# Deeper ring for the bf16 operand pieces using borrowed exp-buffer space, reordered query-stack loads, and one DMA for the minus-max rows

A Trainium2 kernel in raw Bass, reviewed for correctness before it was run.

## The reference

~~~python
import numpy as np
import jax
import jax.numpy as jnp
def _softmax(x, axis=-1):
    return jax.nn.softmax(x, axis=axis)
def _gelu(x):
    return jax.nn.gelu(x, approximate=True)
def _silu(x):
    return jax.nn.silu(x)
def _sigmoid(x):
    return jax.nn.sigmoid(x)
def _layernorm(x, axis=-1, eps=1e-05):
    m = jnp.mean(x, axis=axis, keepdims=True)
    v = jnp.var(x, axis=axis, keepdims=True)
    return (x - m) / jnp.sqrt(v + eps)
def _scatter_add(tgt, idx, src, axis=0):
    return tgt.at[idx].add(src)
def _segment_sum(src, seg, n):
    return jax.ops.segment_sum(src, seg, n)
kernel_name = 'mk_decoder_postln_d1_seqx_r4_e23420'
def setup_inputs(seed: int=0):
    np.random.seed(seed)
    _w = jnp.asarray
    def _rec_inputs():
        import jax
        import jax.numpy as jnp
        _rk = jax.random.key(seed)
        x = -0.0002928 + 1 * jax.random.normal(jax.random.fold_in(_rk, 1), (4, 1024, 256), jnp.float32)
        _lenS = 1024 - jax.random.randint(jax.random.fold_in(_rk, 7), (4,), 0, max(1, 1024 // 4) + 1, jnp.int32)
        _lenS2 = 154 - jax.random.randint(jax.random.fold_in(_rk, 8), (4,), 0, max(1, 154 // 4) + 1, jnp.int32)
        _ctx_1024P = jax.random.normal(jax.random.fold_in(_rk, 11), (4, 16, 256), jnp.float32)
        _ctx_1024c = jax.random.dirichlet(jax.random.fold_in(_rk, 511), 0.3 * jnp.ones((16,), jnp.float32), (4, 154))
        _ctx_1024t = jnp.einsum('bsk,bkd->bsd', _ctx_1024c, _ctx_1024P)
        _ctx_1024t = _ctx_1024t * jax.lax.rsqrt(jnp.mean(jnp.square(_ctx_1024t)) + 1e-12) * 0.953939
        ctx_1024 = -1.39393e-06 + 0.999914 * (_ctx_1024t + 0.3 * jax.random.normal(jax.random.fold_in(_rk, 611), (4, 154, 256), jnp.float32))
        _validS = jnp.arange(1024)[None, :] < _lenS[:, None]
        _validS2 = jnp.arange(154)[None, :] < _lenS2[:, None]
        _causal = jnp.tril(jnp.ones((1024, 1024), dtype=bool))
        mask_BxSxS2_if1 = jnp.where(jnp.ones((4, 1024, 154), dtype=bool), 1, 0).astype(jnp.int32)
        return (x, ctx_1024, mask_BxSxS2_if1)
    x, ctx_1024, mask_BxSxS2_if1 = _rec_inputs()
    def _L0_attn_setup():
        import jax, jax.numpy as jnp
        import numpy as np
        NUM_HEAD = 16
        D_Q = 128
        D_KV = 128
        ROPE_BASE = 10000.0
        def _cos_sin(seq_len, dim):
            pos = jnp.arange(seq_len, dtype=jnp.float32)[:, None]
            ids = jnp.arange(dim // 2, dtype=jnp.float32)
            theta = ROPE_BASE ** (-2.0 * ids) / (dim // 2)
            r = pos * theta[None, :]
            return (jnp.cos(r), jnp.sin(r))
        def _rope(x, cos, sin):
            b, s, d = x.shape
            xv = x.reshape(b, s, d // 2, 2)
            x0, x1 = (xv[..., 0], xv[..., 1])
            out = jnp.stack([x0 * cos - x1 * sin, x1 * cos + x0 * sin], axis=-1)
            return out.reshape(b, s, d)
        key = jax.random.key(seed)
        ks = jax.random.split(key, 10)
        d_model, d_q, d_kv = (256, D_Q, D_KV)
        b, s = (2, 512)
        w = lambda k, i, o: jax.random.normal(k, (i, o), dtype=jnp.float32) * 0.02
        return {'x': jax.random.normal(ks[0], (b, s, d_model), dtype=jnp.float32), 'Wd_q_w': w(ks[1], d_model, d_q), 'Wd_q_b': jnp.zeros((d_q,), jnp.float32), 'Wu_q_w': w(ks[2], d_q, d_model), 'Wu_q_b': jnp.zeros((d_model,), jnp.float32), 'Wq_r_w': w(ks[3], d_q, d_model), 'Wq_r_b': jnp.zeros((d_model,), jnp.float32), 'Wk_r_w': w(ks[4], d_model, d_model), 'Wk_r_b': jnp.zeros((d_model,), jnp.float32), 'Wd_kv_w': w(ks[5], d_model, d_kv), 'Wd_kv_b': jnp.zeros((d_kv,), jnp.float32), 'Wu_k_w': w(ks[6], d_kv, d_model), 'Wu_k_b': jnp.zeros((d_model,), jnp.float32), 'Wu_v_w': w(ks[7], d_kv, d_model), 'Wu_v_b': jnp.zeros((d_model,), jnp.float32), 'Wo_w': w(ks[8], d_model, d_model), 'Wo_b': jnp.zeros((d_model,), jnp.float32)}
    _L0_attn_all = _L0_attn_setup()
    _L0_attn_in = {k: v for k, v in _L0_attn_all.items() if k in ('Wd_q_w', 'Wd_q_b', 'Wu_q_w', 'Wu_q_b', 'Wq_r_w', 'Wq_r_b', 'Wk_r_w', 'Wk_r_b', 'Wd_kv_w', 'Wd_kv_b', 'Wu_k_w', 'Wu_k_b', 'Wu_v_w', 'Wu_v_b', 'Wo_w', 'Wo_b')}
    del _L0_attn_all
    def _L0_xattn_setup():
        import jax, jax.numpy as jnp
        import numpy as np
        HEAD_NUM = 16
        D_MODEL = 256
        NEG = -1000000000.0
        key = jax.random.key(seed)
        ks = jax.random.split(key, 12)
        B, S, D = (2, 512, D_MODEL)
        inp = {'query': jax.random.normal(ks[0], (B, S, D), jnp.float32), 'key': jax.random.normal(ks[1], (B, S, D), jnp.float32), 'value': jax.random.normal(ks[2], (B, S, D), jnp.float32), 'mask': jnp.ones((B, S, S), jnp.int32)}
        scale = 1.0 / np.sqrt(D)
        for i in range(4):
            inp[f'W{i}'] = jax.random.normal(ks[3 + i], (D, D), jnp.float32) * scale
            inp[f'b{i}'] = jnp.zeros((D,), jnp.float32)
        return inp
    _L0_xattn_all = _L0_xattn_setup()
    _L0_xattn_in = {k: v for k, v in _L0_xattn_all.items() if k in ('W0', 'b0', 'W1', 'b1', 'W2', 'b2', 'W3', 'b3')}
    del _L0_xattn_all
    def _L0_ffn_setup():
        import jax, jax.numpy as jnp
        import numpy as np
        N_EXPERT_CAPACITY = 2
        key = jax.random.key(seed)
        k1, k2, k3, k4 = jax.random.split(key, 4)
        B, S, D, E, F = (8, 256, 256, 8, 512)
        x = jax.random.normal(k1, (B, S, D), dtype=jnp.float32)
        choice_w = jax.random.uniform(k2, (E, D), dtype=jnp.float32, minval=-1.0, maxval=1.0) * (1.0 / np.sqrt(D))
        w1 = jax.random.uniform(k3, (E, D, F), dtype=jnp.float32, minval=-1.0, maxval=1.0) * (1.0 / np.sqrt(D))
        w2 = jax.random.uniform(k4, (E, F, D), dtype=jnp.float32, minval=-1.0, maxval=1.0) * (1.0 / np.sqrt(F))
        return {'x': x, 'choice_w': choice_w, 'w1': w1, 'w2': w2}
    _L0_ffn_all = _L0_ffn_setup()
    _L0_ffn_in = {k: v for k, v in _L0_ffn_all.items() if k in ('choice_w', 'w1', 'w2')}
    del _L0_ffn_all
    return {'x': x, 'ctx_1024': ctx_1024, 'mask_BxSxS2_if1': mask_BxSxS2_if1, 'L0_attn_Wd_q_w': _L0_attn_in['Wd_q_w'], 'L0_attn_Wd_q_b': _L0_attn_in['Wd_q_b'], 'L0_attn_Wu_q_w': _L0_attn_in['Wu_q_w'], 'L0_attn_Wu_q_b': _L0_attn_in['Wu_q_b'], 'L0_attn_Wq_r_w': _L0_attn_in['Wq_r_w'], 'L0_attn_Wq_r_b': _L0_attn_in['Wq_r_b'], 'L0_attn_Wk_r_w': _L0_attn_in['Wk_r_w'], 'L0_attn_Wk_r_b': _L0_attn_in['Wk_r_b'], 'L0_attn_Wd_kv_w': _L0_attn_in['Wd_kv_w'], 'L0_attn_Wd_kv_b': _L0_attn_in['Wd_kv_b'], 'L0_attn_Wu_k_w': _L0_attn_in['Wu_k_w'], 'L0_attn_Wu_k_b': _L0_attn_in['Wu_k_b'], 'L0_attn_Wu_v_w': _L0_attn_in['Wu_v_w'], 'L0_attn_Wu_v_b': _L0_attn_in['Wu_v_b'], 'L0_attn_Wo_w': _L0_attn_in['Wo_w'], 'L0_attn_Wo_b': _L0_attn_in['Wo_b'], 'L0_xattn_W0': _L0_xattn_in['W0'], 'L0_xattn_b0': _L0_xattn_in['b0'], 'L0_xattn_W1': _L0_xattn_in['W1'], 'L0_xattn_b1': _L0_xattn_in['b1'], 'L0_xattn_W2': _L0_xattn_in['W2'], 'L0_xattn_b2': _L0_xattn_in['b2'], 'L0_xattn_W3': _L0_xattn_in['W3'], 'L0_xattn_b3': _L0_xattn_in['b3'], 'L0_ffn_choice_w': _L0_ffn_in['choice_w'], 'L0_ffn_w1': _L0_ffn_in['w1'], 'L0_ffn_w2': _L0_ffn_in['w2']}
def reference(x, ctx_1024, mask_BxSxS2_if1, L0_attn_Wd_q_w, L0_attn_Wd_q_b, L0_attn_Wu_q_w, L0_attn_Wu_q_b, L0_attn_Wq_r_w, L0_attn_Wq_r_b, L0_attn_Wk_r_w, L0_attn_Wk_r_b, L0_attn_Wd_kv_w, L0_attn_Wd_kv_b, L0_attn_Wu_k_w, L0_attn_Wu_k_b, L0_attn_Wu_v_w, L0_attn_Wu_v_b, L0_attn_Wo_w, L0_attn_Wo_b, L0_xattn_W0, L0_xattn_b0, L0_xattn_W1, L0_xattn_b1, L0_xattn_W2, L0_xattn_b2, L0_xattn_W3, L0_xattn_b3, L0_ffn_choice_w, L0_ffn_w1, L0_ffn_w2):
    import jax
    import jax.numpy as jnp
    def _L0_attn_ref(x, Wd_q_w, Wd_q_b, Wu_q_w, Wu_q_b, Wq_r_w, Wq_r_b, Wk_r_w, Wk_r_b, Wd_kv_w, Wd_kv_b, Wu_k_w, Wu_k_b, Wu_v_w, Wu_v_b, Wo_w, Wo_b):
        import jax, jax.numpy as jnp
        import numpy as np
        NUM_HEAD = 16
        D_Q = 128
        D_KV = 128
        ROPE_BASE = 10000.0
        def _cos_sin(seq_len, dim):
            pos = jnp.arange(seq_len, dtype=jnp.float32)[:, None]
            ids = jnp.arange(dim // 2, dtype=jnp.float32)
            theta = ROPE_BASE ** (-2.0 * ids) / (dim // 2)
            r = pos * theta[None, :]
            return (jnp.cos(r), jnp.sin(r))
        def _rope(x, cos, sin):
            b, s, d = x.shape
            xv = x.reshape(b, s, d // 2, 2)
            x0, x1 = (xv[..., 0], xv[..., 1])
            out = jnp.stack([x0 * cos - x1 * sin, x1 * cos + x0 * sin], axis=-1)
            return out.reshape(b, s, d)
        b, s, d_model = x.shape
        h = NUM_HEAD
        hd = d_model // h
        scale = jnp.sqrt(jnp.float32(h + D_KV + D_Q))
        def heads(t):
            return t.reshape(b, s, h, hd).transpose(0, 2, 1, 3)
        cos, sin = _cos_sin(s, d_model)
        ct_q = x @ Wd_q_w + Wd_q_b
        qt_c = heads(ct_q @ Wu_q_w + Wu_q_b)
        qt_r = heads(_rope(ct_q @ Wq_r_w + Wq_r_b, cos, sin))
        query = qt_c + qt_r
        ct_kv = x @ Wd_kv_w + Wd_kv_b
        kt_c = heads(ct_kv @ Wu_k_w + Wu_k_b)
        kt_r = heads(_rope(x @ Wk_r_w + Wk_r_b, cos, sin))
        key = kt_c + kt_r
        value = heads(ct_kv @ Wu_v_w + Wu_v_b)
        attn = jnp.einsum('bhqd,bhkd->bhqk', query, key) / scale
        attn = jax.nn.softmax(attn, axis=-1)
        out = jnp.einsum('bhqk,bhkd->bhqd', attn, value)
        out = out.transpose(0, 2, 1, 3).reshape(b, s, d_model)
        return out @ Wo_w + Wo_b
    def _L0_xattn_ref(query, key, value, mask, W0, b0, W1, b1, W2, b2, W3, b3):
        import jax, jax.numpy as jnp
        import numpy as np
        HEAD_NUM = 16
        D_MODEL = 256
        NEG = -1000000000.0
        B, Sq, D = query.shape
        Sk = key.shape[1]
        H, dk = (HEAD_NUM, D // HEAD_NUM)
        q = (query @ W0.T + b0).reshape(B, Sq, H, dk).transpose(0, 2, 1, 3)
        k = (key @ W1.T + b1).reshape(B, Sk, H, dk).transpose(0, 2, 1, 3)
        v = (value @ W2.T + b2).reshape(B, Sk, H, dk).transpose(0, 2, 1, 3)
        scores = jnp.einsum('bhqd,bhkd->bhqk', q, k) / jnp.sqrt(jnp.float32(dk))
        scores = jnp.where(mask[:, None, :, :] == 0, NEG, scores)
        p_attn = jax.nn.softmax(scores, axis=-1)
        x = jnp.einsum('bhqk,bhkd->bhqd', p_attn, v)
        x = x.transpose(0, 2, 1, 3).reshape(B, Sq, D)
        return x @ W3.T + b3
    def _L0_ffn_ref(x, choice_w, w1, w2):
        import jax, jax.numpy as jnp
        import numpy as np
        N_EXPERT_CAPACITY = 2
        B, S, D = x.shape
        E = choice_w.shape[0]
        k = S * N_EXPERT_CAPACITY // E
        probs = jax.nn.softmax(jnp.einsum('bsd,ed->bse', x, choice_w), axis=-1)
        G, I = jax.lax.top_k(jnp.swapaxes(probs, -1, -2), k)
        x_in = jnp.take_along_axis(x[:, None, :, :], I[..., None], axis=2)
        h = jax.nn.silu(jnp.einsum('bekd,edf->bekf', x_in, w1))
        x_mlp = jnp.einsum('bekf,efd->bekd', h, w2)
        b_idx = jnp.arange(B)[:, None, None]
        out = jnp.zeros_like(x).at[b_idx, I].add(G[..., None] * x_mlp)
        return out
    x = _layernorm(x + _L0_attn_ref(x, L0_attn_Wd_q_w, L0_attn_Wd_q_b, L0_attn_Wu_q_w, L0_attn_Wu_q_b, L0_attn_Wq_r_w, L0_attn_Wq_r_b, L0_attn_Wk_r_w, L0_attn_Wk_r_b, L0_attn_Wd_kv_w, L0_attn_Wd_kv_b, L0_attn_Wu_k_w, L0_attn_Wu_k_b, L0_attn_Wu_v_w, L0_attn_Wu_v_b, L0_attn_Wo_w, L0_attn_Wo_b), axis=-1)
    x = _layernorm(x + _L0_xattn_ref(x, ctx_1024, ctx_1024, mask_BxSxS2_if1, L0_xattn_W0, L0_xattn_b0, L0_xattn_W1, L0_xattn_b1, L0_xattn_W2, L0_xattn_b2, L0_xattn_W3, L0_xattn_b3), axis=-1)
    x = _layernorm(x + _L0_ffn_ref(x, L0_ffn_choice_w, L0_ffn_w1, L0_ffn_w2), axis=-1)
    return x
_drawn_inputs = setup_inputs
def setup_inputs(seed=0):
    import zlib
    import numpy as np
    out = dict(_drawn_inputs(seed))
    spreads = {'L0_attn_Wd_q_b': (0.0, 0.8),
     'L0_attn_Wu_q_b': (0.0, 0.8),
     'L0_attn_Wq_r_b': (0.0, 0.8),
     'L0_attn_Wk_r_b': (0.0, 2.0),
     'L0_attn_Wd_kv_b': (0.0, 0.8),
     'L0_attn_Wu_k_b': (0.0, 2.0),
     'L0_attn_Wu_v_b': (0.0, 0.281),
     'L0_attn_Wo_b': (0.0, 0.1),
     'L0_xattn_b0': (0.0, 0.381),
     'L0_xattn_b1': (0.0, 2.0),
     'L0_xattn_b2': (0.0, 0.1),
     'L0_xattn_b3': (0.0, 0.1)}
    factors = {'L0_attn_Wd_q_w': 8.0,
     'L0_attn_Wu_q_w': 8.0,
     'L0_attn_Wq_r_w': 8.0,
     'L0_attn_Wk_r_w': 8.0,
     'L0_attn_Wd_kv_w': 8.0,
     'L0_attn_Wu_k_w': 8.0,
     'L0_attn_Wu_v_w': 8.0}
    for name, (base, spread) in spreads.items():
        noise = np.random.default_rng([zlib.crc32(name.encode()), seed]).standard_normal(out[name].shape)
        drawn = base * np.exp(spread * noise) if base else spread * noise
        out[name] = jnp.asarray(drawn.astype(out[name].dtype))
    for name, factor in factors.items():
        out[name] = (out[name] * factor).astype(out[name].dtype)
    return out
~~~

## The kernel before

This version passed the check below.

Parts that the change does not touch are left out, as marked.

~~~python
from contextlib import ExitStack
import numpy as np
import concourse.bass as bass
from concourse import mybir
F32 = mybir.dt.float32
BF16 = mybir.dt.bfloat16
I32 = mybir.dt.int32
U32 = mybir.dt.uint32
ALU = mybir.AluOpType
ACT = mybir.ActivationFunctionType
AX = mybir.AxisListType
P = 128
B, S, D = 4, 1024, 256
H = 16
HD = D // H
SK = 154
SKR = SK - P
T = S // P
C = D // P
N = 512
HALVES = S // N
LAT = 128
E, F = 8, 512
CAP = S * 2 // E
EPS = 1e-5
TERMS = [(0, 0), (0, 1), (0, 2), (1, 0), (1, 1), (2, 0)]
KQ = HD * len(TERMS)
KM = KQ + 3
MASKED = -float(2 ** 120)
SCALE_SELF = float(1.0 / np.sqrt(np.float32(H + LAT + LAT)))
SCALE_CROSS = float(1.0 / np.sqrt(np.float32(HD)))
G = 2
TILES = G * HALVES
NG = H // G
V32 = 32
VD = HD + 1
VROW = H * VD + V32 - VD
LATENTS = [("ctq", "A")] * 2 + [("ctkv", "A")] * 2
OPERANDS = [("q", "D")] * 8 + [("k", "D")] * 8 + [("v", "D")] * 4
CONTEXT = [("kx", "A"), ("vx", "D"), ("vxr", "D")]
FRONT = LATENTS + OPERANDS + CONTEXT
OUT_SELF = [("o", "D")] * T + [("oT", "DA"[n % 2]) for n in range(4)] + [("y", "D")] * 4
INTO_CROSS = [("x1T", "A")] * 4 + [("qx", "A")] * 4
OUT_CROSS = [("ox", "D")] * T + [("oxT", "DA"[n % 2]) for n in range(4)] + [("yx", "D")] * 4
ROUTING = [("x2T", "DA"[n % 2]) for n in range(4)] + [("lg", "D")]
class Plan:
    def __init__(self, *stages):
        self.items = sum(stages, [])
        self.start = sum(([sum(map(len, stages[:n]))] * len(stage) for n, stage in enumerate(stages)), [])
        self.around = sum(([4 if n else 8] * len(stage) for n, stage in enumerate(stages)), [])
    def nth(self, name, n=0):
        return [i for i, (item, _) in enumerate(self.items) if item == name][n]
    def taken(self, engine, upto):
        return sum(e == engine for _, e in self.items[:upto])
FIRST = Plan(FRONT)
EACH = Plan(OUT_SELF + LATENTS + INTO_CROSS + OPERANDS, OUT_CROSS + CONTEXT + ROUTING)
LAST = Plan(OUT_SELF + INTO_CROSS, OUT_CROSS + ROUTING)
class Place:
    def __init__(self, plan, b=0):
        self.plan, self.b, self.nth, self.waited = plan, b, plan.nth, {}
    def made(self, upto):
        before = 0 if self.plan is FIRST else self.b * len(EACH.items) + len(FRONT)
        return before + (upto + START)
    def taken(self, engine, upto):
        ahead = 10 ** 6
        before = (0 if self.plan is FIRST
                  else self.b * EACH.taken(engine, ahead) + FIRST.taken(engine, ahead))
        return before + (self.plan.taken(engine, upto) + START)
    def bank(self, idx):
        around = self.plan.around[idx]
        return 8 - around + (idx - self.plan.start[idx]) % around
    def piece(self, i):
        name, n = (("q", 4 * (i // 2) + 2 + i % 2) if i < 4 else ("k", 4 * (i // 2 - 2) + 2 + i % 2) if i < 8
                   else ("kx", 0) if i == 8 else ("qx", i - 9))
        return self.nth(name, n)
PIECES = 13
RING = 4
PIECES_OF = [len([n for n in range(i, PIECES, RING) if n != 8]) for i in range(RING)]
SM_SELF, SM_CROSS = H * T, H * 2
ST_SELF, ST_CROSS = NG * HALVES * T * G, NG * (TILES + 1)
LAG = 3
EMPTIED = 5
RING_P = 8
AV_BANK = 7
def burst_end(av, st_group):
    return av + min(TILES, st_group - av % st_group) - 1
def schedule(sm_group, st_group, lead, turn):
    order, av, sm = [], 0, 0
    for k in range((NG + 1) * st_group + lead):
        while sm < NG * sm_group and sm * st_group < (k + 1) * sm_group:
            order.append(("smax", sm))
            sm += 1
        if k >= st_group + turn and (k - turn) % st_group == 0 and (k - turn) // st_group <= NG:
            order.append(("turn", (k - turn) // st_group - 1))
        st = k - st_group - lead
# ... lines 96 to 98 left out
        if last <= st - LAG:
            order += [("av", n) for n in range(av, last + 1)]
            av = last + 1
    return order + [("av", n) for n in range(av, NG * st_group)]
def score_banks(order):
    last_max = max(n for n, (what, _) in enumerate(order) if what in ("smax", "ahead"))
    held, free = {}, [4, 5, 6]
    banks, before = {}, {}
    for n, (what, unit) in enumerate(order):
        if what in ("st", "turn"):
            if n > last_max and len(free) == 3 and order[last_max][0] == "smax":
                free = [0, 1, 2, 3] + free
            bank = free.pop(0)
            free.append(bank)
            banks[what, unit], before[what, unit] = bank, held.get(bank)
            held[bank] = (what, unit)
    return banks, before
TURN_SELF, TURN_CROSS = 3, 4
START = 2
COPIED = 16
BITS = 30
AT_ONCE = 2
TRIES = 2 ** AT_ONCE - 1
TURNS = BITS // AT_ONCE
COLS = 5
UNITS = 2 * B
AHEAD = SM_SELF // NG
ORDER_SELF = schedule(SM_SELF // NG, ST_SELF // NG, 12, TURN_SELF)
ORDER_NEXT = [step for step in ORDER_SELF if step[0] != "smax" or step[1] >= AHEAD]
ORDER_CROSS = schedule(SM_CROSS // NG, ST_CROSS // NG, 18, TURN_CROSS)
ORDER_AHEAD, ahead = [], None
for step in ORDER_CROSS:
    ORDER_AHEAD.append(step)
    if step == ("smax", SM_CROSS - 1):
        ahead = 0
    if step[0] == "st" and ahead is not None and ahead < AHEAD:
        ORDER_AHEAD.append(("ahead", ahead))
        ahead += 1
BANKS_SELF, BEFORE_SELF = score_banks(ORDER_SELF)
BANKS_NEXT, BEFORE_NEXT = score_banks(ORDER_NEXT)
BANKS_CROSS, BEFORE_CROSS = score_banks(ORDER_CROSS)
BANKS_AHEAD, BEFORE_AHEAD = score_banks(ORDER_AHEAD)
SM_ALL, ST_ALL = SM_SELF + SM_CROSS, ST_SELF + ST_CROSS
def decoder_block(nc, a, out):
    ctx = ExitStack()
    with ctx:
        def sb(name, shape, dt=F32):
            return ctx.enter_context(nc.sbuf_tensor(name, shape, dt))
        def sem(name):
            return ctx.enter_context(nc.semaphore(name))
        def dram(name, shape, dt):
            return nc.dram_tensor(name, shape, dt, kind="Internal").ap()
        PS = ctx.enter_context(nc.psum_tensor("banks", [P, 8, N], F32))
        q_parts = dram("q_parts", (3, D, S), BF16)
        qx_parts = dram("qx_parts", (3, D, S), BF16)
        k_parts = dram("k_parts", (3, D, S), BF16)
        kx_parts = dram("kx_parts", (P, 3, C, SK), BF16)
        x2_rows = dram("x2_rows", (B * S, D), F32)
        acc_rows = dram("acc_rows", (B * S, D), F32)
# ... lines 158 to 181 left out
        early = oT[:, :, :].rearrange("p g n -> p (g n)")
        mask_i = early[:, 0:T * SK].bitcast(I32).rearrange("p (t k) -> p t k", k=SK)
        xT = sb("xT", [P, C, S])
        cxT = sb("cxT", [P, C, SK])
        maskb = sb("maskb", [P, T, 160], BF16)
        pT = sb("pT", [P, RING_P, N])
        full, rest = pT[:, 4:6, :], pT[:, 6:8, :]
        ctkv = sb("ctkv", [P, S])
        z = sb("z", [P, T, D])
        iota_f = z[:, 0, :]
        part_x = sb("part_x", [P, 3, C * SK], BF16)
        qxs = sb("qxs", [P, H // 2, S], BF16)
        qst = sb("qst", [P, H, S], BF16)
        kst = sb("kst", [P, H, S], BF16)
        kxst = sb("kxst", [P, H, 160], BF16)
        Vf = sb("V", [P, T, VROW])
        V = Vf[:, :, 0:H * VD].rearrange("p t (h d) -> p t h d", d=VD)
# ... lines 199 to 202 left out
        nmp = sb("nmp", [P, 2, T, 3 * G], BF16)
        nmT = sb("nmT", [3 * G, 2, S], BF16)
        rz = sb("rz", [P, 2, H])
        xb = sb("xb", [P, T, D])
        st6 = sb("st6", [P, T, 6])
        mv = sb("mv", [P, T, 2])
        ve = sb("ve", [P, T])
        rstd = sb("rstd", [P, T])
        lg = sb("lg", [P, T, E])
        lgm = sb("lgm", [P, T])
        lge = sb("lge", [P, T, E])
        lgs = sb("lgs", [P, T])
        prob = sb("prob", [P, T, B * E])
        room_k = kst[:, :, :].rearrange("p h n -> p (h n)").bitcast(F32)
        xTf = room_k[:, 0:C * S].rearrange("p (c n) -> p c n", c=C)
        by_cos = room_k[:, 2 * S:2 * S + C * N].rearrange("p (c n) -> p c n", c=C)
        by_sin = room_k[:, 3 * S:3 * S + C * N].rearrange("p (c n) -> p c n", c=C)
        ctq = room_k[:, 4 * S:5 * S]
        part = room_k[:, 5 * S:8 * S].bitcast(BF16).rearrange("p (r k n) -> p r k n", r=RING, k=3)
        q_room = qst[:, :, :].rearrange("p h n -> p (h n)").bitcast(F32)
        k_room = kst[:, :, :].rearrange("p h n -> p (h n)").bitcast(F32)
        v_room = q_room[:, 4096:8192]
        we1 = [q_room[:, 2048 * i:2048 * i + 1024].rearrange("p (c f) -> p c f", c=C) for i in range(2)]
        we2 = [q_room[:, 2048 * i + 1024:2048 * i + 2048].rearrange("p (c d) -> p c d", d=D) for i in range(2)]
        used = [0]
        def room(words):
            used[0] += words
            return k_room[:, used[0] - words:used[0]]
        xg = [room(2 * D).rearrange("p (j d) -> p j d", d=D) for _ in range(B)]
        xgT = [room(C * CAP).rearrange("p (c j) -> p c j", j=CAP) for _ in range(2)]
        hT = [room(F // P * CAP).rearrange("p (f j) -> p f j", j=CAP) for _ in range(2)]
        yg = [room(2 * D).rearrange("p (j d) -> p j d", d=D) for _ in range(B)]
        vused = [0]
        def vroom(words):
            vused[0] += words
            return v_room[:, vused[0] - words:vused[0]]
        BE = B * E
        by_tile = lambda ap: ap.rearrange("p (t n) -> p t n", n=BE)
# ... lines 241 to 306 left out
        s_p4 = sem("parts_ready")
        s_pw = [sem(f"parts_stored{i}") for i in range(RING)]
        s_ql = [sem(f"q_stack_loaded{i}") for i in range(2)]
        s_kl = [sem(f"k_stack_loaded{i}") for i in range(2)]
        s_kx = sem("kx_stack_loaded")
        s_qx = [sem(f"qx_stack_loaded{i}") for i in range(2)]
        s_pwx = sem("kx_parts_stored")
        s_sm = sem("max_scores_ready")
# ... lines 315 to 318 left out
        s_ne = sem("minus_max_rows_ready")
        s_nl = [sem(f"minus_max_loaded{i}") for i in range(2)]
        s_st = sem("scores_ready")
        s_ex = sem("exp_ready")
# ... lines 323 to 328 left out
        s_le = sem("logits_exp")
        s_x2 = sem("x2_stored")
        blk = ctx.enter_context(nc.Block())
        ROWS_P = lambda ap: ap.rearrange("(t p) d -> p t d", p=P)
        def wait(eng, semaphore, value):
            eng.wait_ge(semaphore, value)
        def wait_apart(eng, *waits):
            values = [v if isinstance(v, int) else eng.to_reg(v) for v in waits[1::2]]
            eng.wait_ge(s_id, 1)
            for semaphore, value in zip(waits[0::2], values):
                eng.wait_ge(semaphore, value)
        def parts_of(i):
            return [part_x[:, k, :] if i == 8 else part[:, i % RING, k, :] for k in range(3)]
        from_one = [s_xb, s_item, s_mask, s_p2, s_evd, s_eva, s_x2, s_nt, s_ne, s_gt, s_y, s_si, s_te, s_ye,
                    s_pk, s_pe2, s_pwx] + s_pw + s_nl
        @blk.sync
        def _(sp):
            for semaphore in from_one:
                sp.sem_inc(semaphore, START)
            def load_x(b):
                if not isinstance(b, int):
                    wait_apart(sp, s_st, (b - 1) * ST_ALL + ST_SELF)
                sp.dma_start(xTf[:, :, :], a["xT"][bass.ds(b * D, D), :].rearrange("(c p) n -> p c n", p=P)
                             ).then_inc(s_x, 16)
                sp.dma_start(cxT[:, :, :], a["ctxT"][bass.ds(b * D, D), :].rearrange("(c p) n -> p c n", p=P)
# ... lines 354 to 367 left out
                        (brow[:, :, :], a["bias_rows"].rearrange("a r d -> a (r d)").to_broadcast([P, 4 * D])
                         .rearrange("p (r d) -> p r d", r=4))]),
                (s_w, [(wo[:, :, :], chunks("Wo")), (w0[:, :, :], chunks("W0T")), (w3[:, :, :], chunks("W3T")),
                       (wch[:, :, :], chunks("choiceT"))]),
            ):
                for dst, src in loads:
                    sp.dma_start(dst, src).then_inc(semaphore, 16)
            load_mask(0)
            load_residual(0)
            def store_piece(b, i, dst, cols):
                sp.wait_ge(s_p4, b * PIECES + i + 1)
                for k in range(3):
                    sp.dma_start(dst[k], part[:, i % RING, k, 0:cols]).then_inc(s_pw[i % RING], 16)
            def store_context(b):
                wait_apart(sp, s_p4, b * PIECES + 9)
                for k in range(3):
                    sp.dma_start(kx_parts[:, k, :, :].rearrange("p c n -> p (c n)"), part_x[:, k, :]
                                 ).then_inc(s_pwx, 16)
                wait_apart(sp, s_pwx, b * 48 + 48 + START)
            def stored(b, i):
                wait_apart(sp, *[w for r in range(RING) for w in (
                    s_pw[r], 48 * (b * PIECES_OF[r] + len([n for n in range(r, i + 1, RING) if n != 8])) + START)])
            def rows_of(parts, c, half):
                rows = parts.rearrange("k (h c d) n -> k c h d n", c=C, d=HD // C)
                return [rows[k, c, :, :, half * N:(half + 1) * N] for k in range(3)]
            def load_stack(dst, parts, mc, which, s, terms=range(len(TERMS))):
                for t in terms:
                    term = TERMS[t]
                    src = parts[term[which], mc * P:(mc + 1) * P, :].rearrange("(h d) n -> d h n", d=HD)
                    sp.dma_start(dst[t:KQ:len(TERMS), :, :], src).then_inc(s, 16)
            def load_minus_max(b, n, rows):
                sp.wait_ge(s_ne, b * 2 * NG + n + 1 + START)
                for p in range(3):
                    sp.dma_start(rows[KQ + p:KQ + p + 1, :, :],
                                 nmT[p * G:(p + 1) * G, n % 2, :]).then_inc(s_nl[n % 2], 16)
            def heads_of(stack, mc):
                return stack[:, mc * 8:(mc + 1) * 8, :]
            def store_front(b, pieces):
                for i in pieces:
                    store_piece(b, i, rows_of(q_parts if i < 4 else k_parts, i % 2, i % 4 // 2), N)
            def load_keys(b, thirds):
                if 0 in thirds:
                    stored(b, 7)
                for i in thirds:
                    mc, third = divmod(i, 3)
                    load_stack(heads_of(kst, mc), k_parts, mc, 1, s_kl[mc], range(2 * third, 2 * third + 2))
            def load_ones():
                sp.dma_start(kst[KQ:KM, :, :].rearrange("p h (a n) -> p (h a) n", n=P),
                             onesb[0:KM - KQ, :].rearrange("p (a n) -> p a n", a=1).to_broadcast(
                                 [KM - KQ, H * T, P])).then_inc(s_on, 16)
            def load_context(b):
                store_context(b)
                for c in range(C):
                    for t, term in enumerate(TERMS):
                        src = kx_parts[:, term[1], c, :].rearrange("(h d) n -> d h n", d=HD)
                        sp.dma_start(kxst[t:KQ:len(TERMS), c * 8:(c + 1) * 8, 0:SK], src).then_inc(s_kx, 16)
            def self_attention(b):
                for g in range(NG):
                    load_minus_max(b, g, qst[:, g * G:(g + 1) * G, :])
            def cross_rows(g):
                return qxs[:, g * G:(g + 1) * G, :] if g < NG // 2 else qst[:, g * G:(g + 1) * G, :]
            def rest_of_batch(b, more):
                if more:
                    load_x(b + 1)
                wait_apart(sp, s_qx[0], b * 96, s_qx[1], b * 96, s_ql[1], b * 96 + 96)
                for i in range(9, 13):
                    mc, half = (i - 9) // 2, (i - 9) % 2
                    store_piece(b, i, [qx_parts[k, mc * P:(mc + 1) * P, half * N:(half + 1) * N]
                                       for k in range(3)], N)
                    if i % 2 == 0:
                        stored(b, i)
                        load_stack(heads_of(qst, 1) if mc else qxs[:, :, :], qx_parts, mc, 0, s_qx[mc])
                if more:
                    wait_apart(sp, s_ql[0], b * 96 + 96, s_ql[1], b * 96 + 96, s_kl[0], b * 96 + 96,
                               s_kl[1], b * 96 + 96)
                    store_front(b + 1, range(4))
                    stored(b + 1, 3)
                    load_stack(heads_of(qst, 0), q_parts, 0, 0, s_ql[0])
                    store_front(b + 1, range(4, 8))
                load_minus_max(b, NG, cross_rows(0))
                for g in range(1, NG):
                    if more and g < NG - 1:
                        load_keys(b + 1, range(g - 1, g))
                    load_minus_max(b, NG + g, cross_rows(g))
                if more:
                    load_ones()
                    at = Place(EACH, b)
                    wait_apart(sp, s_st, b * ST_ALL + ST_ALL)
                    load_stack(heads_of(qst, 1), q_parts, 1, 0, s_ql[1])
                    wait_apart(sp, s_item, at.made(at.nth("ox", T - 1) + 1))
                    load_mask(b + 1)
# ... lines 459 to 466 left out
            store_front(0, range(4))
            stored(0, 3)
            load_stack(heads_of(qst, 0), q_parts, 0, 0, s_ql[0])
            store_front(0, range(4, 8))
            load_keys(0, range(6))
            load_ones()
            load_stack(heads_of(qst, 1), q_parts, 1, 0, s_ql[1])
            load_context(0)
            self_attention(0)
# ... lines 476 to 506 left out
        def _(pool):
# ... lines 508 to 532 left out
            link(pool.memset(kxst[0:KQ, :, SK:160], 0.0))
            pool.memset(maskb[:, :, SK:160], MASKED).then_inc(s_ms, 1)
            def split(b, i0, i1):
                for i in range(i0, i1 + 1):
                    if i < i1:
                        p, cols = i % 2, C * SK if i == 8 else N
                        top, _, _ = parts_of(i)
                        if i >= 2:
                            wait_apart(pool, s_p4, b * PIECES + i - 1)
                        pool.wait_ge(s_p1, b * PIECES + i + 1)
                        pool.tensor_tensor(rest[:, p, 0:cols], full[:, p, 0:cols], top,
                                           ALU.subtract).then_inc(s_p2, 1)
                    if i > i0:
                        i -= 1
                        p, cols = i % 2, C * SK if i == 8 else N
                        _, middle, low = parts_of(i)
                        pool.wait_ge(s_p3, b * PIECES + i + 1)
                        pool.tensor_tensor(low, rest[:, p, 0:cols], middle,
                                           ALU.subtract).then_inc(s_p4, 1)
# ... lines 552 to 575 left out
            def mask_bias(b):
                wait_apart(pool, s_mi, b * 16 + 16)
                pool.tensor_scalar(maskb[:, :, 0:SK], mask_i[:, :, :], 0.0, MASKED, ALU.is_equal,
                                   ALU.mult).then_inc(s_mask, 1)
            def batch(b, more):
# ... lines 581 to 605 left out
            for b in range(B):
                rows = slice(b * S, (b + 1) * S)
                pool.dma_start(acc_rows[rows, :], x2_rows[rows, :]).then_inc(s_sc[b], COPIED)
            for b in range(B):
                pool.wait_ge(s_sc[b], COPIED)
# ... lines 611 to 622 left out
            def experts(i, last):
                for u in range(UNITS):
                    half, b = divmod(u, B)
                    more = not (last and half == 1)
                    if b == 0:
                        wait_apart(pool, s_tk, i * 4 + half * 2 + (3 if more else 2))
# ... lines 629 to 637 left out
                experts(i, False)
            experts(E // 2 - 1, True)
            for b in range(B):
                last_rsqrt(b)
        @blk.scalar
        def _(act):
            def taken_before(at, idx):
                act.wait_ge(s_item, at.made(idx + 1))
            def copy_item(at, idx, dst, cols=N):
                taken_before(at, idx)
                act.activation(dst, PS[:, at.bank(idx), 0:cols], ACT.Copy).then_inc(s_eva, 1)
            def part1(at, b, i):
                p, r, cols = i % 2, i % RING, C * SK if i == 8 else N
                top, _, _ = parts_of(i)
                if i < 8:
                    act.wait_ge(s_evd, at.taken("D", at.piece(i) + 1))
                else:
                    biased(at, b, i)
                    act.wait_ge(s_eva, at.taken("A", at.piece(i) + 1))
                if i == 8:
                    act.wait_ge(s_pwx, 48 * b + START)
                else:
                    act.wait_ge(s_pw[r], 48 * (b * PIECES_OF[r] + len([n for n in range(r, i, RING) if n != 8])) + START)
                act.activation(top, full[:, p, 0:cols], ACT.Copy).then_inc(s_p1, 1)
            def biased(at, b, i):
                idx = at.piece(i)
                taken_before(at, idx)
                act.wait_ge(s_p2, b * PIECES + max(0, i - 1) + START)
                ps = PS[:, at.bank(idx), :]
                if i == 8:
                    for c in range(C):
                        ins = act.activation(full[:, 0, c * SK:(c + 1) * SK], ps[:, c * SK:(c + 1) * SK], ACT.Identity,
                                             bias=bcol[:, 10 + c:11 + c])
                else:
                    c = (i - 9) // 2
                    ins = act.activation(full[:, i % 2, :], ps, ACT.Identity, bias=bcol[:, 12 + c:13 + c])
                ins.then_inc(s_eva, 1)
            def part2(b, i):
                p, cols = i % 2, C * SK if i == 8 else N
                _, middle, _ = parts_of(i)
                act.wait_ge(s_p2, b * PIECES + i + 1 + START)
                act.activation(middle, rest[:, p, 0:cols], ACT.Copy).then_inc(s_p3, 1)
            def latents(at):
                for name, dst, col in (("ctq", ctq, 0), ("ctkv", ctkv, 1)):
                    for half in range(HALVES):
                        idx = at.nth(name, half)
                        taken_before(at, idx)
                        act.activation(dst[:, half * N:(half + 1) * N], PS[:, at.bank(idx), :], ACT.Identity,
                                       bias=bcol[:, col:col + 1]).then_inc(s_eva, 1)
            def attention(b, n0, g0, units, order, banks, scale, kept):
                per = units // NG
                def empty(m):
                    k = m // per
                    act.wait_ge(s_pu, b * ST_ALL + n0 + m + 1)
                    if n0 == 0 and k == 0:
                        act.wait_ge(s_mask, b + 1 + START)
                    act.activation(oT[:, k, :], PS[:, AV_BANK, :], ACT.Copy).then_inc(s_ave, 1)
                for what, n in order:
                    if what == "st":
                        act.wait_ge(s_st, b * ST_ALL + n0 + n + 1)
                        if n == 4:
                            act.wait_ge(s_p4, b * PIECES + kept)
                        if n0 + n >= RING_P:
                            act.wait_ge(s_pu, b * ST_ALL + n0 + n - RING_P + 1)
                        act.activation(pT[:, n % RING_P, :], PS[:, banks[what, n], :], ACT.Exp,
                                       scale=scale).then_inc(s_ex, 1)
                        if n >= EMPTIED and (n - EMPTIED) % per == per - 1:
                            empty(n - EMPTIED)
                    elif what == "turn":
                        m = g0 + n
                        act.wait_ge(s_nt, b * 2 * NG + m + 1 + START)
                        act.wait_ge(s_nl[m % 2], 48 * (b * NG + m // 2) + START)
                        act.activation(nmT[:, m % 2, :], PS[0:3 * G, banks[what, n], :].bitcast(BF16),
                                       ACT.Copy).then_inc(s_ne, 1)
                empty(units - 1)
            def parts(at, b, i0, i1):
                for i in range(i0, i1 + 1):
                    if i < i1:
                        part1(at, b, i)
                    if i > i0:
                        part2(b, i - 1)
            def turned_half(at, name, halves):
                for n in (1, 3):
                    chunk, half = divmod(n, 2) if halves else (n % 2, n // 2)
# ... lines 722 to 725 left out
            def rest_of_batch(b, more):
# ... lines 727 to 736 left out
                attention(b, ST_SELF, NG, ST_CROSS, ORDER_AHEAD if more else ORDER_CROSS,
                          BANKS_AHEAD if more else BANKS_CROSS, SCALE_CROSS, PIECES + 8 if more else PIECES)
                turned_half(at, "oxT", True)
                if more:
# ... lines 741 to 766 left out
        FIRST_STEPS = 4
        DVE_STEPS = FIRST_STEPS + 2 * (T + 4) + 4
        @blk.vector
        def _(dve):
# ... lines 771 to 775 left out
            def ready(at, idx):
                dve.wait_ge(s_item, at.made(idx + 1))
            def copy_item(at, idx, dst, cols=N):
                ready(at, idx)
                dve.tensor_copy(dst, PS[:, at.bank(idx), 0:cols]).then_inc(s_evd, 1)
            def full_free(b, i):
                dve.wait_ge(s_p2, b * PIECES + max(0, i - 1) + START)
            def roped(at, b, i):
                half, name, c0 = i % 4 // 2, "qk"[i // 4], (2, 6)[i // 4]
# ... lines 785 to 1043 left out
            STEPS = 2 * 3
# ... lines 1045 to 1094 left out
        def _(pe):
# ... lines 1096 to 1120 left out
            def turn_normalised(at, b, name, n):
                for k in range(4):
# ... lines 1123 to 1130 left out
                    ins.then_inc(s_item, 1)
            def project(at, idx, w, rhs, half, m, cols=N):
                ps = item(at, idx)
                for c in range(C):
                    ins = pe.matmul(ps[:, 0:cols], w[:, c, m * P:(m + 1) * P], rhs[:, c, half * N:half * N + cols],
                                    start=(c == 0), stop=(c == C - 1))
                ins.then_inc(s_item, 1)
            def maximum(b, n0, n, cross):
                sm_group = (SM_CROSS if cross else SM_SELF) // NG
                g, k = divmod(n, sm_group)
                if k == 0 and g * G % 8 == 0:
                    if cross:
                        pe.wait_ge(s_mask, b + 1 + START)
                        pe.wait_ge(s_qx[g * G // 8], b * 96 + 96)
                        pe.wait_ge(s_kx, b * 192 + 192)
                    else:
# ... lines 1147 to 1151 left out
                if cross:
                    h, u = g * G + k // 2, k % 2
                    for a in range(2):
                        t0, ps = 4 * u + 2 * a, pair[:, a, :]
                        pe.matmul(ps[:, 0:2 * SK], identb[:, :], maskb[:, t0:t0 + 2, 0:SK],
                                  start=True, stop=False, skip_group_check=True)
                        for t in range(t0, t0 + 2):
                            ins = pe.matmul(ps[:, (t - t0) * SK:(t - t0 + 1) * SK],
                                            cross_q(h)[0:KQ, t * P:(t + 1) * P], kxst[0:KQ, h, 0:SK],
                                            start=False, stop=(t == t0 + 1), skip_group_check=True)
                else:
                    h, t = g * G + k // T, k % T
                    for half in range(HALVES):
                        ins = pe.matmul(pair[:, half, :], qst[0:KQ, h, t * P:(t + 1) * P],
                                        kst[0:KQ, h, half * N:(half + 1) * N], start=True, stop=True)
                ins.then_inc(s_sm, 1)
            def cross_q(h):
                return qxs[:, h, :] if h < H // 2 else qst[:, h, :]
            def attention(b, n0, u0, g0, order, cross):
                per = (ST_CROSS if cross else ST_SELF) // NG
# ... lines 1172 to 1182 left out
                for what, n in order:
# ... lines 1184 to 1187 left out
                    elif what == "turn":
                        m = g0 + n
                        pe.wait_ge(s_nm, b * 2 * NG + m + 1)
                        bank_free(what, n)
                        rows = PS[0:3 * G, banks[what, n], :].bitcast(BF16)
                        for t in range(T):
                            ins = pe.transpose(rows[:, t * P:(t + 1) * P], nmp[:, m % 2, t, :], identb[:, :])
                        ins.then_inc(s_nt, 1)
                    elif what == "st":
                        g, k = divmod(n, per)
                        head, half = g * G + k % TILES // HALVES, k % HALVES
                        cols = slice(half * N, (half + 1) * N)
                        if k == 0:
                            if not cross and g == 0:
                                pe.wait_ge(s_on, b * 16 + 16)
                            m = g0 + g
                            pe.wait_ge(s_nl[m % 2], 48 * (b * NG + m // 2 + 1) + START)
                        bank_free(what, n)
                        bank = banks[what, n]
                        ps = PS[:, bank, :]
                        if not cross:
                            kc = k // TILES
                            ins = pe.matmul(ps, kst[0:KM, head, kc * P:(kc + 1) * P],
                                            qst[0:KM, head, cols], start=True, stop=True)
                        elif k < TILES:
                            for t in range(4):
                                pe.matmul(ps[:, t * P:(t + 1) * P], maskb[:, 4 * half + t, 0:P], identb[:, :],
                                          start=(t == 0), stop=False, skip_group_check=True)
                            ins = pe.matmul(ps, kxst[0:KM, head, 0:P], cross_q(head)[0:KM, cols],
                                            start=False, stop=True, skip_group_check=True)
                        else:
                            for j in range(TILES):
                                head, half = g * G + j // HALVES, j % HALVES
                                cols = slice(half * N, (half + 1) * N)
                                rows = PS[V32 * j:V32 * (j + 1), bank, :]
                                for t in range(4):
                                    pe.matmul(rows[:, t * P:(t + 1) * P], maskb[:, 4 * half + t, P:P + V32],
                                              identb[:, :], start=(t == 0), stop=False, skip_group_check=True,
                                              tile_position=(0, V32 * j))
                                ins = pe.matmul(rows, kxst[0:KM, head, P:P + V32], cross_q(head)[0:KM, cols],
                                                start=False, stop=True, skip_group_check=True,
                                                tile_position=(0, V32 * j))
                        ins.then_inc(s_st, 1)
                    else:
                        g, k = divmod(n, per)
                        if k % TILES == 0:
                            made = b * ST_ALL + u0 + burst_end(n, per) + 1
                            (wait_apart if cross and k == TILES else wait)(pe, s_ex, made)
                        if k == 0 and g >= 1:
                            pe.wait_ge(s_ave, b * 2 * NG + (NG if cross else 0) + g)
                        av = PS[:, AV_BANK, :]
                        if not cross:
                            kc, j = divmod(k, TILES)
                            ins = pe.matmul(av[V32 * j:V32 * (j + 1), :], Vf[:, kc, (g * G + j // HALVES) * VD:(g * G + j // HALVES) * VD + V32], pT[:, n % RING_P, :],
                                            start=(kc == 0), stop=(kc == T - 1), tile_position=(0, V32 * j),
                                            skip_group_check=True)
                        elif k < TILES:
                            ins = pe.matmul(av[V32 * k:V32 * (k + 1), :], Vx[:, g * G + k // HALVES, :], pT[:, n % RING_P, :],
                                            start=True, stop=False, tile_position=(0, V32 * k),
                                            skip_group_check=True)
                        else:
                            for j in range(TILES):
                                rows = slice(V32 * j, V32 * j + SKR)
                                ins = pe.matmul(av[V32 * j:V32 * (j + 1), :], Vr[rows, g, :], pT[rows, n % RING_P, :],
                                                start=False, stop=True, skip_group_check=True,
                                                tile_position=(V32 * j, V32 * j))
# ... lines 1254 to 1495 left out
def kernel(**inputs):
# ... lines 1497 to 1500 left out
    args = {n: nc.dram_tensor(f"in_{n}", v.shape, mybir.dt.from_np(v.dtype), kind="ExternalInput").ap()
            for n, v in arrays.items()}
    out = nc.dram_tensor("out", (B * S, D), F32, kind="ExternalOutput").ap()
# ... lines 1504 to 1507 left out
~~~

## The change

The change lets the three-way bf16 splitting of projected operands run further ahead of its DRAM stores. It grows the piece ring from four slots to six, placing the two new slots in the part of `pT` that is idle between attentions. With the deeper ring, the next batch's first stores can go out before the second cross-query stack is loaded. The three small DMAs that carry the negated row maxima into the query stack become one, with the semaphore counts scaled from 48 to 16.

~~~diff
--- before.py
+++ after.py
@@ -73,10 +73,13 @@
         name, n = (("q", 4 * (i // 2) + 2 + i % 2) if i < 4 else ("k", 4 * (i // 2 - 2) + 2 + i % 2) if i < 8
                    else ("kx", 0) if i == 8 else ("qx", i - 9))
         return self.nth(name, n)
 PIECES = 13
-RING = 4
-PIECES_OF = [len([n for n in range(i, PIECES, RING) if n != 8]) for i in range(RING)]
+RING = 6
+def slot(i):
+    return (i - (i > 8)) % RING
+def stored_upto(ring, i):
+    return len([n for n in range(i) if n != 8 and slot(n) == ring])
 SM_SELF, SM_CROSS = H * T, H * 2
 ST_SELF, ST_CROSS = NG * HALVES * T * G, NG * (TILES + 1)
 LAG = 3
 EMPTIED = 5
@@ -217,9 +220,11 @@
         xTf = room_k[:, 0:C * S].rearrange("p (c n) -> p c n", c=C)
         by_cos = room_k[:, 2 * S:2 * S + C * N].rearrange("p (c n) -> p c n", c=C)
         by_sin = room_k[:, 3 * S:3 * S + C * N].rearrange("p (c n) -> p c n", c=C)
         ctq = room_k[:, 4 * S:5 * S]
-        part = room_k[:, 5 * S:8 * S].bitcast(BF16).rearrange("p (r k n) -> p r k n", r=RING, k=3)
+        part = room_k[:, 5 * S:8 * S].bitcast(BF16).rearrange("p (r k n) -> p r k n", r=RING - 2, k=3)
+        lent = pT[:, 0:3, :].rearrange("p r n -> p (r n)").bitcast(BF16).rearrange("p (r k n) -> p r k n", r=2, k=3)
+        parts_at = [part[:, i, :, :] for i in range(RING - 2)] + [lent[:, i, :, :] for i in range(2)]
         q_room = qst[:, :, :].rearrange("p h n -> p (h n)").bitcast(F32)
         k_room = kst[:, :, :].rearrange("p h n -> p (h n)").bitcast(F32)
         v_room = q_room[:, 4096:8192]
         we1 = [q_room[:, 2048 * i:2048 * i + 1024].rearrange("p (c f) -> p c f", c=C) for i in range(2)]
@@ -337,9 +342,9 @@
             eng.wait_ge(s_id, 1)
             for semaphore, value in zip(waits[0::2], values):
                 eng.wait_ge(semaphore, value)
         def parts_of(i):
-            return [part_x[:, k, :] if i == 8 else part[:, i % RING, k, :] for k in range(3)]
+            return [part_x[:, k, :] if i == 8 else parts_at[slot(i)][:, k, :] for k in range(3)]
         from_one = [s_xb, s_item, s_mask, s_p2, s_evd, s_eva, s_x2, s_nt, s_ne, s_gt, s_y, s_si, s_te, s_ye,
                     s_pk, s_pe2, s_pwx] + s_pw + s_nl
         @blk.sync
         def _(sp):
@@ -376,18 +381,18 @@
             load_residual(0)
             def store_piece(b, i, dst, cols):
                 sp.wait_ge(s_p4, b * PIECES + i + 1)
                 for k in range(3):
-                    sp.dma_start(dst[k], part[:, i % RING, k, 0:cols]).then_inc(s_pw[i % RING], 16)
+                    sp.dma_start(dst[k], parts_at[slot(i)][:, k, 0:cols]).then_inc(s_pw[slot(i)], 16)
             def store_context(b):
                 wait_apart(sp, s_p4, b * PIECES + 9)
                 for k in range(3):
                     sp.dma_start(kx_parts[:, k, :, :].rearrange("p c n -> p (c n)"), part_x[:, k, :]
                                  ).then_inc(s_pwx, 16)
                 wait_apart(sp, s_pwx, b * 48 + 48 + START)
             def stored(b, i):
                 wait_apart(sp, *[w for r in range(RING) for w in (
-                    s_pw[r], 48 * (b * PIECES_OF[r] + len([n for n in range(r, i + 1, RING) if n != 8])) + START)])
+                    s_pw[r], 48 * (b * stored_upto(r, PIECES) + stored_upto(r, i + 1)) + START)])
             def rows_of(parts, c, half):
                 rows = parts.rearrange("k (h c d) n -> k c h d n", c=C, d=HD // C)
                 return [rows[k, c, :, :, half * N:(half + 1) * N] for k in range(3)]
             def load_stack(dst, parts, mc, which, s, terms=range(len(TERMS))):
@@ -396,11 +401,9 @@
                     src = parts[term[which], mc * P:(mc + 1) * P, :].rearrange("(h d) n -> d h n", d=HD)
                     sp.dma_start(dst[t:KQ:len(TERMS), :, :], src).then_inc(s, 16)
             def load_minus_max(b, n, rows):
                 sp.wait_ge(s_ne, b * 2 * NG + n + 1 + START)
-                for p in range(3):
-                    sp.dma_start(rows[KQ + p:KQ + p + 1, :, :],
-                                 nmT[p * G:(p + 1) * G, n % 2, :]).then_inc(s_nl[n % 2], 16)
+                sp.dma_start(rows[KQ:KM, :, :], nmT[:, n % 2, :]).then_inc(s_nl[n % 2], 16)
             def heads_of(stack, mc):
                 return stack[:, mc * 8:(mc + 1) * 8, :]
             def store_front(b, pieces):
                 for i in pieces:
@@ -433,15 +436,17 @@
                 for i in range(9, 13):
                     mc, half = (i - 9) // 2, (i - 9) % 2
                     store_piece(b, i, [qx_parts[k, mc * P:(mc + 1) * P, half * N:(half + 1) * N]
                                        for k in range(3)], N)
-                    if i % 2 == 0:
-                        stored(b, i)
-                        load_stack(heads_of(qst, 1) if mc else qxs[:, :, :], qx_parts, mc, 0, s_qx[mc])
+                stored(b, 10)
+                load_stack(qxs[:, :, :], qx_parts, 0, 0, s_qx[0])
                 if more:
                     wait_apart(sp, s_ql[0], b * 96 + 96, s_ql[1], b * 96 + 96, s_kl[0], b * 96 + 96,
                                s_kl[1], b * 96 + 96)
                     store_front(b + 1, range(4))
+                stored(b, 12)
+                load_stack(heads_of(qst, 1), qx_parts, 1, 0, s_qx[1])
+                if more:
                     stored(b + 1, 3)
                     load_stack(heads_of(qst, 0), q_parts, 0, 0, s_ql[0])
                     store_front(b + 1, range(4, 8))
                 load_minus_max(b, NG, cross_rows(0))
@@ -646,9 +651,9 @@
             def copy_item(at, idx, dst, cols=N):
                 taken_before(at, idx)
                 act.activation(dst, PS[:, at.bank(idx), 0:cols], ACT.Copy).then_inc(s_eva, 1)
             def part1(at, b, i):
-                p, r, cols = i % 2, i % RING, C * SK if i == 8 else N
+                p, cols = i % 2, C * SK if i == 8 else N
                 top, _, _ = parts_of(i)
                 if i < 8:
                     act.wait_ge(s_evd, at.taken("D", at.piece(i) + 1))
                 else:
@@ -656,9 +661,9 @@
                     act.wait_ge(s_eva, at.taken("A", at.piece(i) + 1))
                 if i == 8:
                     act.wait_ge(s_pwx, 48 * b + START)
                 else:
-                    act.wait_ge(s_pw[r], 48 * (b * PIECES_OF[r] + len([n for n in range(r, i, RING) if n != 8])) + START)
+                    act.wait_ge(s_pw[slot(i)], 48 * (b * stored_upto(slot(i), PIECES) + stored_upto(slot(i), i)) + START)
                 act.activation(top, full[:, p, 0:cols], ACT.Copy).then_inc(s_p1, 1)
             def biased(at, b, i):
                 idx = at.piece(i)
                 taken_before(at, idx)
@@ -694,8 +699,11 @@
                     act.activation(oT[:, k, :], PS[:, AV_BANK, :], ACT.Copy).then_inc(s_ave, 1)
                 for what, n in order:
                     if what == "st":
                         act.wait_ge(s_st, b * ST_ALL + n0 + n + 1)
+                        if n == 0:
+                            for i in range(RING - 2, RING):
+                                act.wait_ge(s_pw[i], 48 * (b * stored_upto(i, PIECES) + stored_upto(i, kept)) + START)
                         if n == 4:
                             act.wait_ge(s_p4, b * PIECES + kept)
                         if n0 + n >= RING_P:
                             act.wait_ge(s_pu, b * ST_ALL + n0 + n - RING_P + 1)
@@ -705,9 +713,9 @@
                             empty(n - EMPTIED)
                     elif what == "turn":
                         m = g0 + n
                         act.wait_ge(s_nt, b * 2 * NG + m + 1 + START)
-                        act.wait_ge(s_nl[m % 2], 48 * (b * NG + m // 2) + START)
+                        act.wait_ge(s_nl[m % 2], 16 * (b * NG + m // 2) + START)
                         act.activation(nmT[:, m % 2, :], PS[0:3 * G, banks[what, n], :].bitcast(BF16),
                                        ACT.Copy).then_inc(s_ne, 1)
                 empty(units - 1)
             def parts(at, b, i0, i1):
@@ -1200,9 +1208,9 @@
                         if k == 0:
                             if not cross and g == 0:
                                 pe.wait_ge(s_on, b * 16 + 16)
                             m = g0 + g
-                            pe.wait_ge(s_nl[m % 2], 48 * (b * NG + m // 2 + 1) + START)
+                            pe.wait_ge(s_nl[m % 2], 16 * (b * NG + m // 2 + 1) + START)
                         bank_free(what, n)
                         bank = banks[what, n]
                         ps = PS[:, bank, :]
                         if not cross:
~~~

## The check

The check is the build for the chip, then a run in the instruction-level simulator with its race detector on. The run must end, and the outputs must be finite and agree with the reference within bounds. The ways it can end:

A. it passes
B. a data race: two accesses to the same memory (SBUF, PSUM or DRAM) that nothing orders, a PSUM bank conflict among them
C. a semaphore race: a wait that different increments can meet, or an increment or clear that is not ordered with a wait and can change what the wait sees
D. deadlock or hang: instructions wait on each other for ever, whether the build finds the cycle, the simulator stops, or the run times out
E. NaN or inf turns up in an output or on the way
F. wrong values: finite, but they differ from the reference by more than the check allows
G. a read of memory that was never written or still holds another tile's data, or an access out of bounds
H. the build refuses the kernel: no space, an operand or instruction that the hardware rules do not allow, or a check of the builder such as low-precision accumulation
I. the chip stops the program with an error

## The review, before the run

**Borrowed slots in `pT` (highest risk).** `lent` covers `pT[:, 0:3, :]`, which is 1536 fp32 words or 3072 bf16, exactly 2×3×512. `full` and `rest` sit in rows 4 to 7, so they do not overlap it. `slot` puts pieces 4 and 11 in slot 4, and pieces 5 and 12 in slot 5.

- Entry: ACT writes `top` only after `s_evd` (pieces 4, 5) or `s_item` through `biased` (pieces 11, 12). Those items come after the previous attention's last AV matmul in PE order. `full` already relied on the same order. Pool's `low` follows through `s_p1` and `s_p3`.
- Exit: the exps at n = 0, 1, 2 overwrite the slots. ACT now waits at `if n == 0` for both `s_pw[4]` and `s_pw[5]`.
  - Cross with a next batch, kept = 21: `stored_upto(4, 21)` counts pieces 4, 11, 17, which is 3. Slot 5 counts 5, 12, 18, also 3. Index 17 is piece 4 of b+1, and twelve ring pieces per batch divide by six, so the numbering continues correctly.
  - Last cross, kept = 13: 2 and 2.
  - Self: the argument is not shown, but piece 8 makes it 9, giving 1 and 1.

**Ring counts.** Each slot holds two stored pieces per batch: {0,6}, {1,7}, {2,9}, {3,10}, {4,11}, {5,12}. ACT's wait before piece 6 needs piece 0 stored, piece 9 needs piece 2, and piece 11 needs piece 4. Piece 4 of b+1 needs `48*(2b+2)+START`, so piece 11 is stored. Piece 8 keeps `part_x` and `s_pwx`. The four slots left in `kst` still fill 5S to 8S, and `load_keys` still waits `stored(b, 7)` before overwriting them.

**Waits with later increments already issued.** `stored(b, 12)` now follows the issue of pieces 0 to 3 of b+1, so `s_pw[2]` may be rising past `48*(2b+2)+START`. Piece 2 of b+1 is split only after ACT has seen piece 9 stored, and SP stores it only after `s_p4`. The later increments are therefore ordered behind the earlier ones. The same holds for slot 4 in `stored(b, 10)`. The `s_nl` protocol in cross attention already has this shape: turn m+2 is issued before the PE wait for group m.

**Deadlock.** SP delays the second `qx` stack until pieces 0 to 3 of b+1 are stored. Those pieces need the `OPERANDS` items, which PE makes before cross attention. PE needs `s_qx[1]` only at cross group 4. ACT's new wait comes after turn 0, and SP issues the stores of pieces 4 and 5 before `load_minus_max(b, NG, ...)`. ACT finishes its `parts` for the pieces that the new wait counts before entering the attention. No cycle appears.

**Reordered loads.** `qx_parts` is still read only after `stored(b, 10)` or `stored(b, 12)`, and overwritten only after the `s_qx` waits at `b * 96`. Stores to `q_parts` follow the `s_ql` and `s_kl` waits. The last batch skips both `if more` blocks and keeps a valid order.

**Single minus-max DMA.** Source `nmT[:, n % 2, :]` is (6, 1024) and destination `rows[KQ:KM, :, :]` is (3, 2, 1024). Source row p*G+g maps in flat order to (p, g), as the three DMAs did. Unequal shapes are already accepted: `store_piece` writes (128, 512) into (16, 8, 512), and the old form wrote (2, 1024) into (1, 2, 1024). The DMA page of the Trainium skill takes the partition from dim 0 alone; both patterns step partitions only there. There is one load per parity and m//2, so 16 is right. Both shown waits changed together.

**Registers and space.** `stored` now holds six runtime values at once in `wait_apart` instead of four. Two semaphores are added and no SBUF. Numerics are unchanged.

**Least trusted.** An unseen user of `pT[:, 0:3]` or of the old counts deserves the least trust, followed by the builder's handling of the 6-to-3 partition DMA and the extra registers.

Chances: A 0.80, B 0.05, C 0.03, D 0.03, E 0.01, F 0.02, G 0.01, H 0.04, I 0.01.

Forecast: A

## The result

The version failed with a data race.

~~~text
RaceCondition: Single-core race (core 0)
WRITE(pT) without proper synchronization with prior op READ(pT) which is Pool instruction #87, but this WRITE is only synchronized with Pool instructions through #85.
Prior Instruction I-933 :  PL TensorTensor wait:S[part2_ready]>=R[Pool_tmp_926] out=[dt.bfloat16@pT_set+2560:[[8192, 128], [1, 512]]] in=[dt.float32@pT_set+3072:[[4096, 128], [1, 512]], dt.bfloat16@pT_set+2048:[[8192, 128], [1, 512]]] op=AluOpType.subtract  update:S[parts_ready]++1
Current Instruction I-941 :  PL TensorTensor wait:S[part1_ready]>=R[Pool_tmp_938] out=[dt.float32@pT_set+3072:[[4096, 128], [1, 512]]] in=[dt.float32@pT_set+2048:[[4096, 128], [1, 512]], dt.bfloat16@kst_set+10240:[[16384, 128], [1, 512]]] op=AluOpType.subtract  update:S[rest_ready]++1
~~~

## The repair

A later version passed the same check. Against the failing version:

~~~diff
--- before.py
+++ after.py
@@ -538,18 +538,20 @@
             link(pool.memset(kxst[0:KQ, :, SK:160], 0.0))
             pool.memset(maskb[:, :, SK:160], MASKED).then_inc(s_ms, 1)
             def split(b, i0, i1):
                 for i in range(i0, i1 + 1):
                     if i < i1:
                         p, cols = i % 2, C * SK if i == 8 else N
                         top, _, _ = parts_of(i)
                         if i >= 2:
                             wait_apart(pool, s_p4, b * PIECES + i - 1)
+                        elif not (isinstance(b, int) and b == 0):
+                            wait_apart(pool, s_p4, b * PIECES)
                         pool.wait_ge(s_p1, b * PIECES + i + 1)
                         pool.tensor_tensor(rest[:, p, 0:cols], full[:, p, 0:cols], top,
                                            ALU.subtract).then_inc(s_p2, 1)
                     if i > i0:
                         i -= 1
                         p, cols = i % 2, C * SK if i == 8 else N
                         _, middle, low = parts_of(i)
                         pool.wait_ge(s_p3, b * PIECES + i + 1)
                         pool.tensor_tensor(low, rest[:, p, 0:cols], middle,
~~~

## Why

**Which instructions.** The offsets in the message identify both. I-933 writes bf16 offset 2560 of `pT`. The borrowed slots start at 0 and 1536, so 2560 is the third part (1536 + 2·512) of slot 5. It reads fp32 offset 3072, which is row 6, `rest[:, 0, :]`. Slot 5 holds pieces 5 and 12, and only 12 has `i % 2 == 0`. So I-933 is the `low` subtraction of piece 12.

I-941 writes the same `rest[:, 0, :]`. It reads a `top` at bf16 offset 10240 of `kst`, which is fp32 word 5·S, slot 0. Slot 0 holds pieces 0 and 6. Piece 6 waits on `s_p4` in `split`, so I-941 is the `rest` subtraction of piece 0 of the next batch.

**What ordered them before.** `split` guards the reuse of `rest` only here:

`if i >= 2:`
`wait_apart(pool, s_p4, b * PIECES + i - 1)`

Pieces 0 and 1 have no such wait; Pool waits only on `s_p1`. In the old kernel the missing edge came indirectly. With `RING = 4`, ring 0 held pieces 0, 4 and 12, so `PIECES_OF[0]` was 3. ACT's `part1` for piece 0 of batch b+1 waited for `s_pw[0]` to reach 48·3(b+1) + START. That means piece 12 of batch b had been stored. SP stores a piece only after `sp.wait_ge(s_p4, b * PIECES + i + 1)`, so its `low` subtraction had completed. ACT then raised `s_p1`, and Pool inherited the whole chain.

**What the change did.** With `RING = 6`, slot 0 holds pieces 0 and 6. The new wait, 48·2(b+1) + START, proves only that piece 6 of batch b was stored. By the message, nothing Pool had waited on before I-941 covers the `low` of piece 12.

What remains is knowledge that the `rest` subtraction of piece 12 is done. ACT's `part2` waits for it on `s_p2`, and `full_free` for piece 0 asks for the same count. The last Pool subtractions of a batch come in the order `rest` of 12, `low` of 11, `low` of 12. That fits "through #85" against "#87", if each counts as one Pool instruction.

**The repair.** The added arm

`elif not (isinstance(b, int) and b == 0):`
`wait_apart(pool, s_p4, b * PIECES)`

makes Pool wait, before pieces 0 and 1, for all 13 `low` subtractions of each earlier batch. The thirteenth of the previous batch is I-933. This is a real completion wait on the operation that reads `rest`, so it cures the race and does not merely quiet the checker.

It also covers piece 1, which overwrites `rest[:, 1, :]`. Piece 11's `low` reads that half, and it too lies past #85 on this count. For batch 0 there is no earlier reader, and the condition skips the wait.

The repair has no other lines. The ring size, the borrowed `pT` slots, the reordered stack loads and the single minus-max DMA all stayed, and that version passed.

**Not settled.** The message does not say which batch boundary it fired on. It is also not shown whether piece 1 would have been reported next.

## On a chip

The GPSIMD page of the Trainium skill says each Q7 core serves its own 16 partitions and starts the next Pool instruction as soon as it finishes its share of the previous one. Both subtractions use the same 128 partitions, so by inference each core would read its part of `rest` before overwriting it and the values would probably survive. No chip run is shown, and the page gives no measurement of this write-after-read case.

## The review in hindsight

The review missed the fault and gave B a chance of 0.05.

The gap is under "Ring counts", in a sentence that is right but stops short: "ACT's wait before piece 6 needs piece 0 stored, piece 9 needs piece 2, and piece 11 needs piece 4." The `s_pw` waits were checked there for the slots they name. What else the old waits had ordered was not asked.

`rest` was dismissed with "`full` and `rest` sit in rows 4 to 7, so they do not overlap it". That settles its address but not its reuse from one batch to the next.

The printed code was enough to suspect the fault. `split` has `if i >= 2:` with no arm for pieces 0 and 1, so something outside `split` had to order `rest` across the batch boundary. Pool's `batch` is left out, so a wait there could not be excluded. Asking what it was leads to ACT's old wait for piece 0, where ring 0 ended with piece 12. The new list in the review itself, "{0,6}", shows that piece 12 had left that ring.

"Least trusted" pointed at an unseen user of `pT[:, 0:3]` or of the old counts, the 6-to-3 partition DMA and the registers. The mention of the old counts came nearest: the order of `rest` did rest on an old count, but in code that was printed. The others were not at fault.

## What to carry to other kernels

When a ring is made deeper or its slots are renumbered, list everything that followed from each old wait, not only that its own slot was free. A wait on one buffer may be the only thing that orders another. Look for guards that skip the first trips, such as `if i >= 2`, and name the edge that covers those trips at the wrap into the next batch. Where the cover comes through another buffer's semaphore, add a direct wait on the reader's completion, and keep the other wait for the buffer it guards.
